# A change to a kernel

A Trainium2 kernel in raw Bass. Each change is traced through the code before it is run; then its result is given, and at the end why.

## The inputs

From the reference program:

~~~python
kernel_name = 'mk_conv_preact_d2_conv_nchw256_r4_79ef8e'
~~~

The reference program's inputs, by name, type and shape:

~~~text
x: float32 [8, 64, 16, 16]
L0_conv_Wq: float32 [64, 64]
L0_conv_Wk: float32 [64, 64]
L0_conv_Wv: float32 [64, 64]
L0_conv_off_w: float32 [144, 64, 3, 3]
L0_conv_off_b: float32 [144]
L0_conv_attn_w: float32 [72, 64, 3, 3]
L0_conv_attn_b: float32 [72]
L0_conv_Wo: float32 [64, 64]
L1_conv_p1_w: float32 [32, 64, 3, 3]
L1_conv_p1_b: float32 [32]
L1_conv_p2_w: float32 [32, 64, 3, 3]
L1_conv_p2_b: float32 [32]
L1_conv_p_w: float32 [64, 32, 3, 3]
L1_conv_p_gn_g: float32 [64]
L1_conv_p_gn_b: float32 [64]
L1_conv_c1_w: float32 [64, 64, 1, 1]
L1_conv_gn1_g: float32 [64]
L1_conv_gn1_b: float32 [64]
L1_conv_c2_w: float32 [64, 64, 3, 3]
L1_conv_c2_b: float32 [64]
~~~

## The kernel

This version passes the check below. Parts that the changes do not touch are left out, as marked.

~~~python
from contextlib import ExitStack
import numpy as np
import concourse.bass as bass
from concourse import mybir
ALU = mybir.AluOpType
ACT = mybir.ActivationFunctionType
F32 = mybir.dt.float32
F32R = mybir.dt.float32r
I32 = mybir.dt.int32
AX_X = mybir.AxisListType.X
N, C, H, W = 8, 64, 16, 16
HEADS, KS = 8, 3
K2 = KS * KS
HD = C // HEADS
CD = 32
P = 128
HALF = N // 2
DUO = 2
HW = H * W
PW = W + 2
NCH = 3 * K2 * HEADS
KHW = K2 * HEADS * W
EPS = 1e-5
LO_ROW = 32
STEP = 0.5 * (W - 1) * (2.0 / W)
CHUNKS = ((0, 2), (2, 4), (6, 4), (10, 4), (14, 2))
NC = len(CHUNKS)
XM = 4
CKM = K2 * XM * HEADS
CXM = XM * HEADS
CVM = XM * C
CONV_BANKS = ((1,), (0, 1), (0, 1), (0, 1), (0,))
WIN = 2
ND = 2 * WIN + 1
PADX = W - 1
VW = W + 2 * PADX
FULL = 2 * (W - 1) + 1
DYS = (0, -1, 1, -2, 2)
STEPS_X = ((-2, 4), (-2, 4), (-2, 4), (-1, 2), (-1, 2))
BASES = (-2, -2, -2, -1, -1)
STEP0 = (0, 4, 8, 12, 14)
BASE0 = 16
CELLS = 21
GROUPS = ((0, 8, 2), (8, 16, 5))
APPLY = ((0,), (1,), (2,), (3, 4))
TERMS = (4, 4, 4, 4, 5)
VCOLS = W + 3
PIECES = (0, 5, VCOLS)
RANGES = ((0, 5), (5, 10), (10, PW))
DVE_IMAGES = (N, N // 2, N)
LOW_TAPS = (0, 5, K2)
BEFORE = (0, 1, 2, 0, 0)
BETWEEN = (3, 2, 2, 0, 0)
WARM_LOAD, WARM_START, WARM_CHUNK = 11, 26, (0, 0, 0, 16, 10)
WARM_IN = (5, 4, 0)
PARTS = 3
G0, G_IN, G_C1, G_P, NORMS = 0, 1, 3, 5, 7
C_GB = 0
C_GD = C_GB + P
C_RAMP = C_GD + P
C_ID = C_RAMP + 2 * W - 1
NCONST = C_ID + P
def shape_constants():
    c = np.zeros((P, NCONST), np.float32)
    i = np.arange(P)
    c[i, C_ID + i] = 1
    same_group = (i[:, None] % C) // 2 == (i[None, :] % C) // 2
    c[:, C_GB:C_GB + P] = 0.5 * (same_group & (i[:, None] // C == i[None, :] // C))
    c[:, C_GD:C_GD + P] = c[:, C_GB:C_GB + P] * np.where(i[:, None] == i[None, :], 1, -1)
    c[:, C_RAMP:C_RAMP + 2 * W - 1] = np.arange(1 - W, W)
    return c
def build(nc, x, consts, w_off, w_v, off_bias, w_o, w12, b12, wp, wc1, wc2, vecs, out):
    with ExitStack() as ctx:
        def sb(name, shape, dt=F32):
            return ctx.enter_context(nc.sbuf_tensor(name, shape, dt))
        def sem(name):
            return ctx.enter_context(nc.semaphore(name))
        cst = sb("cst", [P, NCONST])
        x_b = sb("x_b", [P, HALF, HW])
        w12_s = sb("w12_s", [P, K2, C])
        wc1_s = sb("wc1_s", [P, C])
        wc2_s = sb("wc2_s", [P, K2, C])
        wp_s = sb("wp_s", [P, K2, 2, C])
        w_v_s = sb("w_v_s", [P, C])
        bias_s = sb("bias_s", [P, NCH])
        bias_r = sb("bias_r", [P, NCH], F32R)
        ones_r = sb("ones_r", [P, P], F32R)
        u = sb("u", [P, 3 * K2, W, HEADS])
        mod = sb("mod", [P, K2, W, HEADS])
        dist = sb("dist", [P, 2 * CKM])
        hat = sb("hat", [P, 2, ND, 2 * CKM])
        prod = sb("prod", [P, CELLS * CKM])
        cell_t = sb("cell_t", [P, 4, P])
        cell = sb("cell", [P, ND, CXM])
        vd = sb("vd", [P, ND, 2, VCOLS, C])
        part = sb("part", [P, PARTS, ND, CVM])
        comb_t = sb("comb_t", [P, W // 2, P])
        w_o_s = sb("w_o_s", [P, C])
        edge = sb("edge", [P, CKM])
        vmin = sb("vmin", [P, NC])
        vfar_sum = sb("vfar_sum", [P, NC])
        vflag = sb("vflag", [P, 2, NC])
        vtotal = sb("vtotal", [1, 1])
        vcount = sb("vcount", [1, 1], I32)
        ones = sb("ones", [P, 1])
        warm = sb("warm", [P, 1])
        pow_out = sb("pow_out", [P, 1])
        v, dv = vd[:, :, 0], vd[:, :, 1]
        lo_rows = slice(0, C)
        vfar = part[:, :, :, :].rearrange("p b d s -> p (b d s)")[:, 0:VW * C].rearrange("p (x c) -> p x c", c=C)
        fmove = sb("fmove", [P, 1])
        fcell = sb("fcell", [P, W * HEADS])
        hat_flat = hat[:, :, :, :].rearrange("p b d s -> p (b d s)")
        fdist = hat_flat[:, 0:2 * KHW].rearrange("p (a k q) -> p a k q", a=2, k=K2)
        fprod = hat_flat[:, 2 * KHW:3 * KHW].rearrange("p (k q) -> p k q", k=K2)
        fpart = hat_flat[:, 3 * KHW:3 * KHW + W * C].rearrange("p (x c) -> p x c", c=C)
        far_sum = prod[:, 0:W * C].rearrange("p (x c) -> p x c", c=C)
        far_t = prod[:, W * C:2 * W * C].rearrange("p (j q) -> p j q", q=P)
        vec_s = sb("vec_s", [P, 5])
        b12_s = sb("b12_s", [P, 1])
        bn = sb("bn", [P, NORMS, HALF, 6])
        mv = sb("mv", [P, NORMS, HALF, 2])
        sq = sb("sq", [P, NORMS, N])
        ab = sb("ab", [P, NORMS, 4, N])
        half_pow = sb("half_pow", [P, N])
        x1 = sb("x1", [P, HALF, HW])
        neg_b = sb("neg_b", [P, 1])
        w_raw = prod[0:C, 0:K2 * NCH].rearrange("p (t q) -> p t q", q=NCH)
        with ExitStack() as conv_scope:
            def conv_sb(name, shape, dt=F32R):
                return conv_scope.enter_context(nc.sbuf_tensor(name, shape, dt))
            g_t = conv_sb("g_t", [C, PW, PW, N], F32)
            g_pair = conv_sb("g_pair", [P, PW, PW, N])
            g_cross = conv_sb("g_cross", [P, PW, PW, N])
            w_pair = conv_sb("w_pair", [P, 2 * KS, NCH])
            w_v_pair = conv_sb("w_v_pair", [P, C])
            w_v_cross = conv_sb("w_v_cross", [P, C])
            w_cross = conv_sb("w_cross", [P, K2, NCH])
        g1 = sb("g1", [P, HALF, PW, PW])
        keep = sb("keep", [C, DUO * HW])
        r12, maxima = (v[lo_rows, i].rearrange("p x c -> p (x c)")[:, 0:HALF * HW].rearrange(
            "p (b r q) -> p b r q", b=2, r=2) for i in range(2))
        pooled = sb("pooled", [P, 2, PW, PW])
        c_aff = x_b
        pre = comb_t[:, :, :].rearrange("p j q -> p (j q)").rearrange("p (n q) -> p n q", q=HW)
        g2 = sb("g2", [P, HALF, PW, PW])
        u_flat = u[:, :, :, :].rearrange("p k x h -> p (k x h)")
        res, x1_b = (u_flat[:, i * HALF * HW:(i + 1) * HALF * HW].rearrange("p (n q) -> p n q", q=HW)
                     for i in range(2))
        psum = ctx.enter_context(nc.psum_tensor("bank", [P, 8, 512], F32))
        bank = [psum[:, i, :] for i in range(8)]
        comb_bank, cell_bank, y0_banks = bank[4], bank[5], bank[6:8]
        ld_x = [sem(f"ld_x{i}") for i in range(2)]
        ld_gb = sem("ld_gb")
        ld_cst = sem("ld_cst")
        pow_warm = sem("pow_warm")
        ld_w0 = [sem(f"ld_w0_{i}") for i in range(4)]
        ld_w12, ld_wp, ld_vec, ld_c = sem("ld_w12"), sem("ld_wp"), sem("ld_vec"), sem("ld_c")
        zeroed = sem("zeroed")
        bias_zero = sem("bias_zero")
        v_zero = sem("v_zero")
        w_high = sem("w_high")
        w_pair_ready = sem("w_pair_ready")
        w_split = sem("w_split")
        bias_high = sem("bias_high")
        bias_low = sem("bias_low")
        g_normed = sem("g_normed")
        g_shifted = sem("g_shifted")
        w_v_ready = sem("w_v_ready")
        g_high = sem("g_high")
        g_low = sem("g_low")
        g_copied = sem("g_copied")
        step = sem("step")
        stats_in = sem("stats_in")
        stats_ps = sem("stats_ps")
        var_ready = sem("var_ready")
        rstd_ready = sem("rstd_ready")
# ... lines 178 to 183 left out
        dv_ready = sem("dv_ready")
        moved = [[sem(f"moved{i}_{k}") for i in range(ND)] for k in range(2)]
        base_steps = sem("base_steps")
        off_ps = sem("off_ps")
# ... lines 188 to 196 left out
        part_ready = sem("part_ready")
        part_used = sem("part_used")
        flag_in = sem("flag_in")
        flag_ps = sem("flag_ps")
        flag_sb = sem("flag_sb")
        comb_ts = sem("comb_ts")
        y0_ps = sem("y0_ps")
# ... lines 204 to 232 left out
        v_dram = nc.dram_tensor("v_rows", [P + 2 * (H - 1) * N, W * C], F32, kind="Internal").ap()
# ... lines 234 to 236 left out
        lo, hi = slice(0, C), slice(C, P)
        def inner(tile, n0, n, part=slice(0, P)):
            return tile[part, n0:n0 + n, 1:H + 1, 1:W + 1]
        def rows_cols(ap):
            return ap.rearrange("p (y x) -> p y x", x=W)
        def group_stats(s):
            b, q = {G0: (7, 0), G_IN: (5, 0), G_IN + 1: (4, 0), G_C1: (2, HW), G_C1 + 1: (6, HW), G_P: (0, HW),
                    G_P + 1: (4, HW)}[s]
            return bank[b][:, q:q + 3 * HALF]
        def cell_blocks(c, g):
            q0, q1, _ = GROUPS[g]
            cols = (q1 - q0) * CHUNKS[c][1] * HEADS
            n = -(-cols // P)
            return n, cols // n, 2 * g, bank[(2, 3)[g]]
        def group_ps(c, g):
            q0, q1, _ = GROUPS[g]
            n = (q1 - q0) * CHUNKS[c][1] * HEADS
            return bank[3][:, 2 * P:2 * P + n] if g else cell_bank[:, 0:n]
        def cells_ps(c, i):
            cx = CHUNKS[c][1] * HEADS
            g = 0 if STEP0[i] < GROUPS[0][1] else 1
            q = STEP0[i] - GROUPS[g][0]
            return group_ps(c, g)[:, q * cx:(q + STEPS_X[i][1]) * cx]
        def base_sums(c, engine, queue):
            cx = CHUNKS[c][1] * HEADS
            taps = prod[:, 0:K2 * CELLS * cx].rearrange("p (k s) -> p k s", k=K2)[:, :, BASE0 * cx:CELLS * cx]
            done = 4 * c
            engine.tensor_tensor(taps[:, 0:4], taps[:, 0:4], taps[:, 4:8], ALU.add).then_inc(base_steps, 1)
            queue.wait_ge(base_steps, done + 1)
            engine.tensor_tensor(taps[:, 0:2], taps[:, 0:2], taps[:, 2:4], ALU.add).then_inc(base_steps, 1)
            queue.wait_ge(base_steps, done + 2)
            engine.tensor_tensor(taps[:, 0], taps[:, 0], taps[:, 1], ALU.add).then_inc(base_steps, 1)
            queue.wait_ge(base_steps, done + 3)
            engine.tensor_tensor(cell[:, :, 0:cx], taps[:, 0].rearrange("p (q s) -> p q s", s=cx),
                                 taps[:, 8].rearrange("p (q s) -> p q s", s=cx), ALU.add).then_inc(base_steps, 1)
        R12_BANK, C1_BANK, P_BANK, OUT_BANK = (0, 4), (2, 6), (0, 4), (2, 6)
        def pair_banks(b):
            return psum[:, b:b + 2, 0:HW]
        @block.sync
        def _(sp):
# ... lines 277 to 290 left out
            def row_parts(i):
                d = DYS[i] * N
                return (slice(0, P - d), slice(d, P)) if d > 0 else (slice(-d, P), slice(0, P + d))
            sp.wait_ge(v_zero, 2)
            sp.wait_ge(dv_zero, 1)
            for k, copied in enumerate((1, 4)):
                sp.wait_ge(v_ready, copied)
                sp.wait_ge(dv_ready, k + 1)
                for i in range(1, ND):
                    dst, src = row_parts(i)
                    at = BASES[i] - BASES[0]
# ... lines 302 to 309 left out
            for half in range(2):
                for k in range(2):
                    rows = slice(half * C + k * CD, half * C + (k + 1) * CD)
                    sp.dma_start(wp_s[rows, :, k, :], wp).then_inc(ld_wp, 16)
            sp.wait_ge(flag_sb, 1)
            count = sp.value_load(vcount[0:1, 0:1], min_val=0, max_val=2 * NC * P)
            with sp.If(count > 0):
                sp.wait_ge(far_row_done, 1)
# ... lines 318 to 334 left out
        def _(pool):
# ... lines 336 to 346 left out
            def rstd(s, cols):
                pool.wait_ge(var_ready, s + 1)
                nc.gpsimd.tensor_tensor(ab[:, s, 2, 0:cols], ab[:, s, 1, 0:cols], half_pow[:, 0:cols],
                                        ALU.pow).then_inc(rstd_ready, 1)
            rstd(G0, HALF)
            def borders_and_mask():
                pool.wait_ge(off_ps, NC)
                nc.gpsimd.memset(keep[:, :], 1.0).then_inc(keep_ready, 1)
                pool.wait_ge(keep_ready, 1)
                nc.gpsimd.memset(keep[:, :].rearrange("p (r i) -> p r i", i=W)[:, :, W - 1:W], 0.0)
                for padded in (g1, pooled, g2):
                    last = nc.gpsimd.memset(padded[:, :, :, :], 0.0)
                last.then_inc(borders, 1)
# ... lines 360 to 367 left out
            for c in range(NC):
                pool.wait_ge(prod_ready, ND * (c + 1))
                if c:
                    pool.wait_ge(part_ready, ND * c)
                base_sums(c, nc.gpsimd, pool)
                if c == NC - 2:
# ... lines 374 to 376 left out
        def image_parts(n, r):
            rows, m = (lo, hi)[n // HALF], n % HALF
            xa, xb = max(RANGES[r][0], 1), min(RANGES[r][1], W + 1)
            return (g_t[:, xa:xb, 1:H + 1, n].rearrange("p x y -> p y x"),
                    rows_cols(x_b[rows, m, :])[:, :, xa - 1:xb - 1],
                    ab[rows, G0, 2, m:m + 1], ab[rows, G0, 3, m:m + 1])
        @block.scalar
        def _(act):
# ... lines 385 to 401 left out
            def normalised(r):
                act.wait_ge(g_zero, 1)
                act.wait_ge(norm_ready, 1)
                for n in range(DVE_IMAGES[r], N):
                    to, image, scale, shift = image_parts(n, r)
                    nc.scalar.activation(to, image, ACT.Identity, bias=shift, scale=scale).then_inc(g_ready, 1)
            def copy_high(r):
                act.wait_ge(g_normed, r + 1)
                from_act = sum(N - n for n in DVE_IMAGES[0:r + 1])
                if from_act:
                    act.wait_ge(g_ready, from_act)
                xa, xb = RANGES[r]
                xl = max(xa, 1)
                nc.scalar.activation(g_pair[hi, xl - 1:xb - 1], g_t[:, xl:xb], ACT.Copy).then_inc(g_shifted, 1)
                nc.scalar.activation(g_cross[hi, xa:xb], g_t[:, xa:xb], ACT.Copy).then_inc(g_copied, 1)
            copy_high(0)
            normalised(1)
            copy_high(1)
            def copy_values(half):
                act.wait_ge(v_zero, 2)
                act.wait_ge(v_ps, half + 1)
                for b in range(2 * half, 2 * half + 2):
                    nc.scalar.activation(v[:, 0, 2 + 4 * b:2 + 4 * (b + 1), :],
                                         bank[4 + b][:, :].rearrange("p (x q) -> p x q", q=P)[:, :, 0:C],
                                         ACT.Copy).then_inc(v_ready, 1)
# ... lines 427 to 440 left out
            def sizes(c):
                w = CHUNKS[c][1]
                return w, K2 * w * HEADS
            def functions(c, part, i):
                w, ck = sizes(c)
                return hat[:, c % 2, i, part * ck:(part + 1) * ck].rearrange("p (k x h) -> p k x h", x=w, h=HEADS)
            def displacement(c, part):
                x0, w = CHUNKS[c]
                return u[:, part * K2:(part + 1) * K2, x0:x0 + w, :]
            def sizes_and_modulation(c):
                x0, w = CHUNKS[c]
                xs = slice(x0, x0 + w)
                act.wait_ge(u_ready, c + 1)
                nc.scalar.activation(mod[:, :, xs, :], u[:, 2 * K2:, xs, :], ACT.Sigmoid).then_inc(mod_ready, 1)
                nc.scalar.activation(dist[:, 0:2 * K2 * w * HEADS].rearrange("p (k x h) -> p k x h", x=w, h=HEADS),
                                     u[:, 0:2 * K2, xs, :], ACT.Abs, scale=STEP).then_inc(dist_done, 1)
                if c >= 2:
                    act.wait_ge(prod_ready, ND * (c - 1))
            def row_distances(c):
                for i in range(1, ND):
                    nc.scalar.activation(functions(c, 1, i), displacement(c, 1), ACT.Abs, bias=-float(DYS[i]),
                                         scale=STEP).then_inc(dist_done, 1)
            def short_of(c):
                for i in range(1, ND):
                    nc.scalar.activation(functions(c, 0, i), displacement(c, 0), ACT.Relu, bias=float(i - 2),
                                         scale=-STEP).then_inc(dist_done, 1)
            def row_hats(c):
                _, ck = sizes(c)
                act.wait_ge(dist_done, (2 * ND - 1) * c + ND)
                nc.scalar.activation(hat[:, c % 2, 0, 0:2 * ck], dist[:, 0:2 * ck], ACT.Relu, bias=1.0, scale=-1.0)
                nc.scalar.activation(hat[:, c % 2, 1:ND, ck:2 * ck], hat[:, c % 2, 1:ND, ck:2 * ck], ACT.Relu,
                                     bias=1.0, scale=-1.0).then_inc(hat_ready, 1)
            def steps_x(c):
                _, ck = sizes(c)
                act.wait_ge(dist_done, (2 * ND - 1) * (c + 1))
                nc.scalar.activation(hat[:, c % 2, 1:ND, 0:ck], hat[:, c % 2, 1:ND, 0:ck], ACT.Relu,
                                     bias=1.0, scale=-1.0).then_inc(hat_ready, 1)
                nc.scalar.activation(dist[:, 0:2 * ck], dist[:, 0:2 * ck], ACT.Relu, bias=-float(WIN),
                                     accum_out=vfar_sum[:, c:c + 1]).then_inc(far_test, 1)
            def copy_sums(c, g):
                n, size, b0, bank_ps = cell_blocks(c, g)
                act.wait_ge(tap_ps, len(GROUPS) * c + g + 1)
                if c:
                    act.wait_ge(cell_ps, len(GROUPS) * (c - 1) + g + 1)
                nc.scalar.activation(cell_t[0:size, b0:b0 + n, :],
                                     bank_ps[0:size, 0:n * P].rearrange("p (b q) -> p b q", q=P),
                                     ACT.Copy).then_inc(cell_ts, 1)
            def evacuate(c):
                x0, w = CHUNKS[c]
                act.wait_ge(part_used, ND * (c + 1))
                nc.scalar.activation(comb_t[:, x0 // 2:(x0 + w) // 2, :],
                                     comb_bank[:, 0:w * C].rearrange("p (j q) -> p j q", q=P),
                                     ACT.Copy).then_inc(comb_ts, 1)
# ... lines 494 to 520 left out
            def branches(g):
                act.wait_ge(r12_ps, g + 1)
                both = pair_banks(R12_BANK[g])
                if g:
                    act.wait_ge(scanned, 1)
                nc.scalar.activation(r12[:, 1], both[hi], ACT.Relu, bias=b12_s[hi, 0:1]).then_inc(r12_ready, 1)
                if g:
                    act.wait_ge(scanned, 2)
                nc.scalar.activation(r12[:, 0].rearrange("p r (x y) -> p r y x", y=H),
                                     both[lo].rearrange("p r (y x) -> p r y x", x=W), ACT.Relu,
                                     bias=b12_s[lo, 0:1]).then_inc(r12_ready, 1)
            def affine_c(g):
                act.wait_ge(norm_ready, g + 2)
                for r in range(2):
                    last = nc.scalar.activation(c_aff[:, DUO * g + r, :], pair_banks(C1_BANK[g])[:, r],
                                                ACT.Identity, bias=ab[:, G_C1 + g, 3, r:r + 1],
                                                scale=ab[:, G_C1 + g, 2, r:r + 1])
                last.then_inc(caff_ready, 1)
            def second_input(g):
                n = DUO * g
                act.wait_ge(pre_ready, n + 1)
                nc.scalar.activation(inner(g2, n, 1)[:, 0], rows_cols(pre[:, n, :]), ACT.Relu,
                                     bias=ab[:, G_P + g, 3, 0:1]).then_inc(g2_ready, 1)
# ... lines 544 to 557 left out
        def _(ve):
            steps = [0]
            def tick(ins):
                steps[0] += 1
                ins.then_inc(step, 1)
                return steps[0]
            def link(ins):
                ve.wait_ge(step, tick(ins))
            def norm_stats(s, views, loads=()):
                cols = len(views)
                for n, view in enumerate(views):
                    if loads and n % 2 == 0:
                        ve.wait_ge(loads[n // 2], 32)
                    last = nc.vector.bn_stats(bn[:, s, n, :], view)
                link(last)
                for n in range(cols):
                    last = nc.vector.bn_aggr(mv[:, s, n, :], bn[:, s, n, :])
                last.then_inc(stats_in, 1)
            def group_variance(s, cols=DUO):
                ve.wait_ge(stats_ps, s + 1)
                stat = group_stats(s)
                means, apart = stat[:, 0:2 * cols].rearrange("p (n t) -> p t n", t=2), stat[:, 2 * cols:3 * cols]
                link(nc.vector.tensor_copy(sq[:, s, 0:cols], apart))
                link(nc.vector.tensor_tensor(sq[:, s, 0:cols], apart, sq[:, s, 0:cols], ALU.mult))
                nc.vector.scalar_tensor_tensor(ab[:, s, 1, 0:cols], means[:, 1], EPS, sq[:, s, 0:cols],
                                               ALU.add, ALU.add).then_inc(var_ready, 1)
                link(nc.vector.tensor_copy(ab[:, s, 0, 0:cols], means[:, 0]))
            def affine(s, cols, gamma=None, beta=None, extra=None):
                ve.wait_ge(rstd_ready, s + 1)
                scale, shift = ab[:, s, 2, 0:cols], ab[:, s, 3, 0:cols]
                if gamma is not None:
                    link(nc.vector.tensor_scalar(scale, scale, gamma, None, ALU.mult))
                ins = nc.vector.scalar_tensor_tensor(shift, ab[:, s, 0, 0:cols], -1.0, scale, ALU.mult, ALU.mult)
                if beta is not None:
                    link(ins)
                    ins = nc.vector.tensor_scalar(shift, shift, beta, extra, ALU.add, ALU.add)
                ins.then_inc(norm_ready, 1)
            def far_displacements():
                def wait(n):
                    ve.wait_ge(far, n)
                def run(base, steps):
                    for j, ins in enumerate(steps):
                        ins().then_inc(far, 1)
                        wait(base + j + 1)
                    ve.sem_inc(far_runs, 1)
                    return base + len(steps)
# ... lines 604 to 606 left out
                def hat_steps(a, src, i):
                    t = fdist[:, a]
                    ramp = cst[:, bass.ds(C_RAMP + i, 1)]
                    return [lambda: nc.vector.tensor_copy(fmove[:, :], ramp),
                            lambda: nc.vector.tensor_scalar(t, src, STEP, fmove[:, 0:1], ALU.mult, ALU.subtract),
                            lambda: nc.vector.scalar_tensor_tensor(t, t, -1.0, t, ALU.mult, ALU.min),
                            lambda: nc.vector.tensor_scalar(t, t, 1.0, 0.0, ALU.add, ALU.max)]
                def row_steps(i):
                    return hat_steps(1, uy, i) + [
                        lambda: nc.vector.tensor_tensor(fdist[:, 1], fdist[:, 1], m, ALU.mult)]
                def cell_steps(i):
                    return hat_steps(0, ux, i) + [
                        lambda: nc.vector.tensor_tensor(fprod, fdist[:, 0], fdist[:, 1], ALU.mult),
                        lambda: nc.vector.tensor_reduce(fcell[:, :], fprod.rearrange("p k q -> p q k"),
                                                        AX_X, ALU.add),
                        lambda: nc.vector.tensor_tensor(
                            fpart.rearrange("p x (h e) -> p (x h) e", e=HD),
                            vfar[:, bass.ds(i, W), :].rearrange("p x (h e) -> p (x h) e", e=HD),
                            fcell[:, :].unsqueeze(2).to_broadcast([P, W * HEADS, HD]), ALU.mult),
                        lambda: nc.vector.tensor_tensor(far_sum, far_sum, fpart, ALU.add)]
                ROW, CELL = 5, 8
                per_row = ROW + FULL * CELL
                ve.wait_ge(part_used, ND * NC)
                first = run(0, [lambda: nc.vector.memset(vfar[:, :, :], 0.0),
                                lambda: nc.vector.memset(far_sum, 0.0)])
# ... lines 632 to 640 left out
                for b in range(2):
                    last = nc.vector.tensor_copy(far_t[:, b * W // 4:(b + 1) * W // 4, :],
                                                 bank[b][:, :].rearrange("p (j q) -> p j q", q=P))
                last.then_inc(far_ts, 1)
                ve.wait_ge(far_y, 1)
                for par in range(2):
                    add_input(par, 0, CHUNKS[-1][0] // 2).then_inc(far_added, 1)
                ve.wait_ge(far_added, 2)
            def add_input(par, j0, j1):
                def columns(t):
                    return t[:, :, :].rearrange("p n (y j a) -> p a j y n", a=2, j=W // 2)[:, par, j0:j1]
                return nc.vector.tensor_tensor(columns(x1), y0_banks[par][:, :].rearrange(
                    "p (j y n) -> p j y n", y=H, n=HALF)[:, j0:j1], columns(x_b), ALU.add)
            def residual(c):
                x0, w = CHUNKS[c]
                ve.wait_ge(y0_ps, c + 1)
                for par in range(2):
                    last = add_input(par, x0 // 2, (x0 + w) // 2)
                return last
            nc.vector.memset(g_t[:, :, :, :], 0.0).then_inc(g_zero, 1)
            norm_stats(G0, [x_b[:, n, :] for n in range(HALF)], ld_x)
            group_variance(G0, HALF)
# ... lines 663 to 668 left out
            nc.vector.tensor_copy(w_v_pair[lo, :], w_v_s[lo, :])
            link(nc.vector.tensor_copy(w_v_cross[:, :], w_v_s[:, :]))
            nc.vector.tensor_tensor(w_v_cross[hi, :], w_v_s[hi, :], w_v_cross[hi, :].bitcast(F32),
                                    ALU.subtract).then_inc(w_v_ready, 1)
# ... lines 673 to 675 left out
            from_act = 0
            for r, (xa, xb) in enumerate(RANGES):
                for n in range(DVE_IMAGES[r]):
                    to, image, scale, shift = image_parts(n, r)
                    last = nc.vector.tensor_scalar(to, image, scale, shift, ALU.mult, ALU.add)
                last.then_inc(g_normed, 1)
                from_act += N - DVE_IMAGES[r]
                ve.wait_ge(g_normed, r + 1)
                if from_act:
                    ve.wait_ge(g_ready, from_act)
                nc.vector.tensor_copy(g_pair[lo, xa:xb], g_t[:, xa:xb]).then_inc(g_high, 1)
                ve.wait_ge(g_high, r + 1)
                nc.vector.tensor_tensor(g_cross[lo, xa:xb], g_t[:, xa:xb], g_pair[lo, xa:xb].bitcast(F32),
                                        ALU.subtract).then_inc(g_low, 1)
                if r == 0:
# ... lines 691 to 695 left out
            def chunk(c):
                x0, w = CHUNKS[c]
                cx = w * HEADS
                ck = K2 * cx
                cv = w * C
                cells = prod[:, 0:K2 * CELLS * cx].rearrange("p (k q s) -> p q k s", k=K2, s=cx)
                bases = slice(BASE0, BASE0 + ND)
                def product(i):
                    at, n = STEPS_X[i]
                    base = cells[:, BASE0 + i:BASE0 + i + 1]
                    return nc.vector.tensor_tensor(
                        cells[:, STEP0[i]:STEP0[i] + n],
                        hat[:, c % 2, at + 3:at + 3 + n, 0:ck].rearrange("p d (k s) -> p d k s", s=cx),
                        base.to_broadcast([P, n, K2, cx]), ALU.mult)
                def weighted(to, kind, i, xa, n, stride, weights):
                    v0 = vd[:, i, kind, xa:xa + w, :]
                    moved_by = bass.AP(v0.tensor, v0.offset, [v0.ap[0], [stride, n], [HD, cx], [1, HD]])
                    return nc.vector.tensor_tensor(to.rearrange("p d (q e) -> p d q e", e=HD), moved_by,
                                                   weights.unsqueeze(3).to_broadcast([P, n, cx, HD]), ALU.mult)
                def next_part():
                    n = applied[0]
                    applied[0] += 1
                    if n >= PARTS:
                        ve.wait_ge(part_used, n - PARTS + 1)
                    return part[:, n % PARTS, :, 0:cv]
                def apply_bases():
                    to = next_part()
                    ve.wait_ge(base_steps, 4 * (c + 1))
                    last = weighted(to, 0, 0, x0, ND, 2 * VCOLS * C, cell[:, :, 0:cx])
                    last.then_inc(part_ready, 1)
                def apply_steps(rows):
                    to = next_part()
                    d = 0
                    for i in rows:
                        if c < 2 and i == 0:
                            ve.wait_ge(v_ready, (1, 4)[c])
                            ve.wait_ge(dv_ready, c + 1)
                        if c < 2 and i:
                            ve.wait_ge(moved[c][i], 16)
                        ve.wait_ge(cell_ps, len(GROUPS) * c + (1 if STEP0[i] < GROUPS[0][1] else 2))
                        at, n = STEPS_X[i]
                        last = weighted(to[:, d:d + n], 1, i, x0 + at + 2 - BASES[i] + BASES[0], n, C,
                                        cells_ps(c, i).rearrange("p (d q) -> p d q", d=n))
                        d += n
                    last.then_inc(part_ready, 1)
                ve.wait_ge(hat_ready, 2 * c + 1)
                ve.wait_ge(mod_ready, c + 1)
                if c:
                    ve.wait_ge(base_steps, 4 * c)
                made_bases = tick(nc.vector.tensor_tensor(
                    cells[:, bases], hat[:, c % 2, :, ck:2 * ck].rearrange("p d (k s) -> p d k s", s=cx),
                    mod[:, :, x0:x0 + w, :].rearrange("p k x h -> p k (x h)").unsqueeze(1).to_broadcast(
                        [P, ND, K2, cx]), ALU.mult))
                nc.vector.tensor_tensor_reduce(out=edge[:, 0:ck], in0=hat[:, c % 2, 0, 0:ck],
                                               in1=hat[:, c % 2, 0, ck:2 * ck], scale=1.0, scalar=2.0,
                                               op0=ALU.add, op1=ALU.min, accum_out=vmin[:, c:c + 1])
                ve.wait_ge(step, made_bases)
                ve.wait_ge(hat_ready, 2 * c + 2)
                for i in range(ND):
                    product(i).then_inc(prod_ready, 1)
                if c == NC - 1:
                    ve.wait_ge(prod_ready, ND * NC)
                    window_test()
                for m, rows in enumerate(APPLY):
                    if c and m == 2:
                        residual(c - 1)
                    apply_steps(rows)
                if c == NC - 1:
                    ve.wait_ge(flag_ps, 1)
                    link(nc.vector.tensor_reduce(vtotal[:, :], bank[1][0:1, 0:2 * NC], AX_X, ALU.add))
                    nc.vector.tensor_copy(vcount[:, :], vtotal[:, :]).then_inc(flag_sb, 1)
                apply_bases()
            def window_test():
                ve.wait_ge(far_test, NC)
                nc.vector.tensor_scalar(vflag[:, 0, :], vmin[:, :], 0.0, None, ALU.is_le)
                nc.vector.tensor_scalar(vflag[:, 1, :], vfar_sum[:, :], 0.0, None, ALU.is_gt).then_inc(flag_in, 1)
            for c in range(NC):
                chunk(c)
            ve.wait_ge(flag_sb, 1)
            count = ve.value_load(vcount[0:1, 0:1], min_val=0, max_val=2 * NC * P)
            with ve.If(count > 0):
                far_displacements()
            residual(NC - 1).then_inc(x1_ready, 1)
            def x1_stats(g):
                norm_stats(G_IN + g, [x1[:, DUO * g + j, :] for j in range(DUO)])
            def first_input(g):
                s = G_IN + g
                ve.wait_ge(rstd_ready, s + 1)
                for j in range(DUO):
                    n = DUO * g + j
                    nc.vector.tensor_scalar(inner(g1, n, 1)[:, 0], rows_cols(x1[:, n, :]), ab[:, s, 0, j:j + 1],
                                            ab[:, s, 2, j:j + 1], ALU.subtract, ALU.mult).then_inc(g1_ready, 1)
            ve.wait_ge(x1_ready, 1)
            x1_stats(0)
            group_variance(G_IN)
            x1_stats(1)
            ve.wait_ge(borders, 1)
            first_input(0)
            group_variance(G_IN + 1)
            first_input(1)
            ve.wait_ge(ld_vec, 32)
            nc.vector.tensor_scalar(neg_b[:, :], vec_s[:, 4:5], -1.0, None, ALU.mult).then_inc(neg_ready, 1)
            def c1_stats(g):
                ve.wait_ge(c_ps, g + 1)
                norm_stats(G_C1 + g, [pair_banks(C1_BANK[g])[:, r] for r in range(2)])
            def reverse(ap):
                n = ap.ap[-1][1]
                return bass.AP(ap.tensor, ap.offset + n - 1, [ap.ap[0], [-1, n]])
            def pools(g):
                for k, b in enumerate((1, 0)):
                    ve.wait_ge(r12_ready, 2 * g + k + 1)
                    nc.vector.tensor_tensor_scan(reverse(maxima[:, b].rearrange("p r q -> p (r q)")),
                                                 reverse(keep[:, :]),
                                                 reverse(r12[:, b].rearrange("p r q -> p (r q)")), 0.0,
                                                 ALU.mult, ALU.max).then_inc(scanned, 1)
                ve.wait_ge(scanned, 2 * (g + 1))
                for r, rows in enumerate((lo, hi)):
                    nc.vector.tensor_tensor(pooled[rows, g, 1:H + 1, 1:W + 1],
                                            maxima[:, 0, r].rearrange("p (x y) -> p y x", y=H),
                                            rows_cols(maxima[:, 1, r]), ALU.add).then_inc(pooled_ready, 1)
            def p_stats(g):
                ve.wait_ge(p_ps, g + 1)
                norm_stats(G_P + g, [pair_banks(P_BANK[g])[:, r] for r in range(2)])
            def c1_affine(g):
                affine(G_C1 + g, DUO, vec_s[:, 2:3], vec_s[:, 3:4], vec_s[:, 1:2])
            def both_branches(g):
# ... lines 822 to 825 left out
                for r in range(2):
                    nc.vector.scalar_tensor_tensor(pre[:, DUO * g + r, :], pair_banks(P_BANK[g])[:, r],
                                                   ab[:, s, 2, r:r + 1], c_aff[:, DUO * g + r, :], ALU.mult,
                                                   ALU.add).then_inc(pre_ready, 1)
                n = DUO * g + 1
                ve.wait_ge(pre_ready, n + 1)
                nc.vector.tensor_scalar(inner(g2, n, 1)[:, 0], rows_cols(pre[:, n, :]), ab[:, s, 3, 1:2], 0.0,
                                        ALU.add, ALU.max).then_inc(g2_half, 1)
            def results(g):
                ve.wait_ge(o_ps, g + 1)
                for k in range(DUO):
                    n = DUO * g + k
                    nc.vector.scalar_tensor_tensor(res[:, n, :], pair_banks(OUT_BANK[g])[:, k], neg_b[:, 0:1],
                                                   x1_b[:, n, :], ALU.max, ALU.add).then_inc(res_ready, 1)
            c1_stats(0)
            pools(0)
# ... lines 842 to 858 left out
        def _(pe):
            ident = cst[:, C_ID:C_ID + P]
            def group_mean(s, cols=DUO):
                pe.wait_ge(stats_in, s + 1)
                stat = group_stats(s)
                nc.tensor.matmul(stat[:, 0:2 * cols], cst[:, C_GB:C_GB + P],
                                 mv[:, s, 0:cols, :].rearrange("p n t -> p (n t)"), start=True, stop=True)
                nc.tensor.matmul(stat[:, 2 * cols:3 * cols], cst[:, C_GD:C_GD + P], mv[:, s, 0:cols, 0], start=True,
                                 stop=True).then_inc(stats_ps, 1)
            def keep_warm(n, ps):
                for _ in range(n):
                    nc.tensor.matmul(ps.rearrange("p (a q) -> p a q", q=P), ones_r[:, :],
                                     ones_r[:, :].unsqueeze(1).to_broadcast([P, 4, P]), start=True, stop=True)
            pe.wait_ge(zeroed, 2)
            keep_warm(WARM_LOAD, bank[0][:, :])
            pe.wait_ge(ld_gb, 16)
            group_mean(G0, HALF)
            keep_warm(WARM_START, bank[0][:, :])
            def values(half):
                pe.wait_ge(w_v_ready, 1)
                for ready in (g_low, g_copied, g_shifted):
                    pe.wait_ge(ready, len(RANGES) - 1 + half)
                for x in range(half * W // 2, (half + 1) * W // 2):
                    for src, w in ((g_pair, w_v_pair), (g_cross, w_v_cross)):
                        last = nc.tensor.matmul(bank[4 + x // 4][:, (x % 4) * P:(x % 4 + 1) * P].rearrange(
                            "p (a c) -> p a c", c=C), src[:, x + 1, 1:H + 1, :].rearrange("p y n -> p (y n)"),
                            w[:, :].unsqueeze(1).to_broadcast([P, 2, C]), start=(src is g_pair),
                            stop=(src is g_cross))
                last.then_inc(v_ps, 1)
            def column_ps(c, j):
                if c == 0:
                    return bank[1 + j][:, j * NCH:(j + 1) * NCH]
                return bank[CONV_BANKS[c][j // 2]][:, (j % 2) * NCH:(j % 2 + 1) * NCH]
            def ranges_for(x):
                return 1 + sum(xb <= min(x + KS, PW - 1) for _, xb in RANGES)
            def pair_taps(c, j):
                x = CHUNKS[c][0] + j
                for ready in (g_high, g_shifted):
                    pe.wait_ge(ready, ranges_for(x))
                if c and j == (2 if c == 1 else 0):
                    pe.wait_ge(u_ready, c)
                for t in range(2 * KS):
                    ky, single = t // 2, t % 2
                    nc.tensor.matmul(column_ps(c, j), g_pair[:, x + 2 * single, ky:ky + H, :].rearrange("p y n -> p (y n)"),
                                     w_pair[:, t, :], start=(t == 0), stop=False)
            def cross_taps(c, j):
                x = CHUNKS[c][0] + j
                for ready in (g_low, g_copied):
                    pe.wait_ge(ready, ranges_for(x))
                for t in range(K2):
                    ky, kx = t // KS, t % KS
                    if c == 0 and t in LOW_TAPS:
                        pe.wait_ge(w_split, LOW_TAPS.index(t) + 1)
                    nc.tensor.matmul(column_ps(c, j), g_cross[:, x + kx, ky:ky + H, :].rearrange("p y n -> p (y n)"),
                                     w_cross[:, t, :], start=False, stop=False)
                if c == 0:
                    pe.wait_ge(bias_low, 1)
                last = nc.tensor.matmul(column_ps(c, j), ones_r[:, :], bias_r[:, :], start=False, stop=True)
                if j == CHUNKS[c][1] - 1:
                    last.then_inc(off_ps, 1)
            def conv_column(c, j):
                pair_taps(c, j)
                cross_taps(c, j)
            def tap_sum(c, g):
                q0, _, rows = GROUPS[g]
                n, size, _, out_ps = cell_blocks(c, g)
                cx = CHUNKS[c][1] * HEADS
                pe.wait_ge(prod_ready, ND * c + rows)
                for b in range(n):
                    for t in range(K2):
                        at = (t * CELLS + q0) * cx + b * size
                        last = nc.tensor.matmul(out_ps[0:size, b * P:(b + 1) * P], prod[:, at:at + size], ident,
                                                start=(b == 0 and t == 0), stop=(b == n - 1 and t == K2 - 1),
                                                is_transpose=True)
                last.then_inc(tap_ps, 1)
            def cells_back(c, g):
                n, size, b0, _ = cell_blocks(c, g)
                pe.wait_ge(cell_ts, len(GROUPS) * c + g + 1)
                out_ps = group_ps(c, g)
                for b in range(n):
                    last = nc.tensor.transpose(out_ps[:, b * size:(b + 1) * size], cell_t[0:size, b0 + b, :],
                                               cst[0:size, C_ID:C_ID + size])
                last.then_inc(cell_ps, 1)
            def row_sum(c, m):
                w, nd = CHUNKS[c][1], TERMS[m]
                n = ND * c + m
                pe.wait_ge(part_ready, n + 1)
                for d in range(nd):
                    for j in range(w // 2):
                        last = nc.tensor.matmul(comb_bank[:, j * P:(j + 1) * P], part[:, n % PARTS, d, j * P:(j + 1) * P], ident,
                                                start=(m == 0 and d == 0 and j == 0),
                                                stop=(m == ND - 1 and d == nd - 1 and j == w // 2 - 1),
                                                is_transpose=True)
                last.then_inc(part_used, 1)
            def project(out_banks, src, j0, j1, done):
                for par in range(2):
                    rows = slice(par * C, (par + 1) * C)
                    for half in range(2):
                        last = nc.tensor.matmul(
                            out_banks[par][half * C:(half + 1) * C, j0 * C:j1 * C], w_o_s[rows, :],
                            src[rows, j0:j1, :].rearrange("p j (y n) -> p j y n", n=N)[
                                :, :, :, half * HALF:(half + 1) * HALF], start=True, stop=True)
                last.then_inc(done, 1)
            def y0(c):
                x0, w = CHUNKS[c]
                pe.wait_ge(comb_ts, c + 1)
                project(y0_banks, comb_t, x0 // 2, (x0 + w) // 2, y0_ps)
            pe.wait_ge(w_pair_ready, 2)
            pe.wait_ge(ld_cst, 16)
            for j in range(CHUNKS[0][1]):
                pair_taps(0, j)
            for j in range(CHUNKS[0][1]):
                cross_taps(0, j)
            for half in range(2):
                for j in range(2 * half, 2 * half + 2):
                    conv_column(1, j)
                values(half)
            pe.wait_ge(v_ready, 4)
            pe.wait_ge(ld_w0[3], 16)
            pending = [(c, j) for c in range(2, NC) for j in range(CHUNKS[c][1])]
            for c in range(NC):
                for k in range(BEFORE[c]):
                    conv_column(*pending.pop(0))
                if WARM_CHUNK[c]:
                    pe.wait_ge(u_ready, NC)
                    keep_warm(WARM_CHUNK[c], bank[0][:, :])
                tap_sum(c, 0)
                if c:
                    y0(c - 1)
                cells_back(c, 0)
                tap_sum(c, 1)
                cells_back(c, 1)
                if c == NC - 1:
                    pe.wait_ge(flag_in, 1)
                    nc.tensor.matmul(bank[1][0:1, 0:2 * NC], ones[:, :],
                                     vflag[:, :, :].rearrange("p a c -> p (a c)"), start=True,
                                     stop=True).then_inc(flag_ps, 1)
                for m in range(ND):
                    if m < BETWEEN[c]:
                        conv_column(*pending.pop(0))
                    if c == NC - 1 and m == ND - 1:
                        pe.wait_ge(flag_sb, 1)
                        count = pe.value_load(vcount[0:1, 0:1], min_val=0, max_val=2 * NC * P)
                    row_sum(c, m)
            y0(NC - 1)
            with pe.If(count > 0):
                pe.wait_ge(far_ts, 1)
                for j in range(W // 2):
                    last = nc.tensor.transpose(bank[j // 4][:, (j % 4) * P:(j % 4 + 1) * P],
                                               far_sum[:, 2 * j:2 * j + 2, :].rearrange("p x c -> p (x c)"), ident)
                last.then_inc(far_tp, 1)
                pe.wait_ge(far_ts, 2)
                project(y0_banks, far_t, 0, W // 2, far_y)
            keep_warm(WARM_IN[0], bank[0][:, :])
            group_mean(G_IN)
            keep_warm(WARM_IN[1], bank[0][:, :])
            group_mean(G_IN + 1)
            keep_warm(WARM_IN[2], bank[0][:, :])
            def image(ap):
                return ap.rearrange("p (y x) -> p y x", x=W)
            def window(tile, rows, n, t):
                ky, kx = t // KS, t % KS
                return tile[rows, n, ky:ky + H, kx:kx + W]
            def branch_conv(g, between):
                for t in range(K2):
                    if t in between:
                        group_mean(between[t])
                    for r, rows in enumerate((lo, hi)):
                        for b in range(2):
                            for k in range(2):
                                cols = slice(b * C + k * CD, b * C + (k + 1) * CD)
                                last = nc.tensor.matmul(image(bank[R12_BANK[g] + r][cols, 0:HW]),
                                                        w12_s[rows, t, b * CD:(b + 1) * CD],
                                                        window(g1, rows, DUO * g + k, t),
                                                        start=(t == 0), stop=(t == K2 - 1))
                last.then_inc(r12_ps, 1)
            def skip_conv(g):
                for r, rows in enumerate((lo, hi)):
                    for k in range(2):
                        last = nc.tensor.matmul(image(bank[C1_BANK[g] + r][k * C:(k + 1) * C, 0:HW]), wc1_s[rows, :],
                                                window(g1, rows, DUO * g + k, K2 // 2), start=True, stop=True)
                last.then_inc(c_ps, 1)
            def pool_conv(g, between):
                pe.wait_ge(pooled_ready, 2 * (g + 1))
                for t in range(K2):
                    if t in between:
                        group_mean(between[t])
                    for r, rows in enumerate((lo, hi)):
                        for k in range(2):
                            last = nc.tensor.matmul(image(bank[P_BANK[g] + r][k * C:(k + 1) * C, 0:HW]),
                                                    wp_s[rows, t, k, :], window(pooled, rows, g, t),
                                                    start=(t == 0), stop=(t == K2 - 1))
                last.then_inc(p_ps, 1)
            def out_conv(g, between):
                pe.wait_ge(g2_ready, g + 1)
                pe.wait_ge(g2_half, g + 1)
                for t in range(K2):
                    if t in between:
                        group_mean(between[t])
                    for k, rows in enumerate((lo, hi)):
                        for r in range(2):
                            last = nc.tensor.matmul(image(bank[OUT_BANK[g] + k][r * C:(r + 1) * C, 0:HW]),
                                                    wc2_s[rows, t, :], window(g2, rows, DUO * g + r, t),
                                                    start=(t == 0), stop=(t == K2 - 1))
                last.then_inc(o_ps, 1)
# ... lines 1064 to 1066 left out
            for g in range(2):
                pe.wait_ge(g1_ready, DUO * (g + 1))
                branch_conv(g, {4: G_C1} if g else {})
                skip_conv(g)
            pool_conv(0, {})
# ... lines 1072 to 1074 left out
_LAYOUT = ("x", "consts", "w_off", "w_v", "off_bias", "w_o", "w12", "b12", "wp", "wc1", "wc2", "vecs")
def kernel(**inputs):
# ... lines 1077 to 1083 left out
    def by_tap(off, attn):
        off = off.reshape((HEADS, K2, 2) + off.shape[1:])
        attn = attn.reshape((1, HEADS, K2) + attn.shape[1:])
        both = _np.concatenate([_np.moveaxis(off, 2, 0), attn])
        return _np.swapaxes(both, 1, 2).reshape((NCH,) + attn.shape[3:])
# ... lines 1089 to 1103 left out
    for name in _LAYOUT:
        t = _np.ascontiguousarray(arrays[name])
        feed[f"in_{name}"] = t
        args.append(nc.dram_tensor(f"in_{name}", t.shape, _mybir.dt.from_np(t.dtype), kind="ExternalInput").ap())
    args.append(nc.dram_tensor("out_0", (N, C, H, W), F32, kind="ExternalOutput").ap())
# ... lines 1109 to 1111 left out
~~~

## The check

Each version is built for the chip and then run in the instruction-level simulator with its race detector on. The run must end, and the outputs must be finite and agree with the reference within bounds. A version can fail by a data race, a semaphore race, a deadlock, NaN or inf, wrong values, a read of memory that it has not written, or a refusal by the build. The simulator fills memory that was never written with NaN and refuses most reads of bytes that still belong to an earlier tile. The race detector takes semaphore waits and drains, with what follows from them, as order. Queue order serves between TensorE's matmuls and transposes, except in the row-tile case below; on another engine it does not order a compute instruction's write after an earlier compute instruction's read, whatever the distance. It also counts as data races, when nothing orders them, two engines on one PSUM bank and 32-partition quadrant, reads included; two matmuls from different row tiles of one tiling mode into one bank and quadrant; and two Pool instructions in which different Q7 cores both read or both write the same 16 partitions, the cores being counted from each operand's start partition. A wait on an engine's compute instruction covers its earlier compute instructions. Most reads of SBUF or PSUM bytes last written under another tensor's name are refused, padding included.

## Change 1, to the kernel above

~~~diff
--- before.py
+++ after.py
@@ -42,8 +42,8 @@
 BASE0 = 16
 CELLS = 21
 GROUPS = ((0, 8, 2), (8, 16, 5))
-APPLY = ((0,), (1,), (2,), (3, 4))
-TERMS = (4, 4, 4, 4, 5)
+APPLY = ((0,), (1,), (), (3, 4), (2,))
+TERMS = (4, 4, 5, 4, 4)
 VCOLS = W + 3
 PIECES = (0, 5, VCOLS)
 RANGES = ((0, 5), (5, 10), (10, PW))
@@ -53,7 +53,7 @@
 BETWEEN = (3, 2, 2, 0, 0)
 WARM_LOAD, WARM_START, WARM_CHUNK = 11, 26, (0, 0, 0, 16, 10)
 WARM_IN = (5, 4, 0)
-PARTS = 3
+PARTS = 5
 G0, G_IN, G_C1, G_P, NORMS = 0, 1, 3, 5, 7
 C_GB = 0
 C_GD = C_GB + P
@@ -125,11 +125,12 @@
         half_pow = sb("half_pow", [P, N])
         x1 = sb("x1", [P, HALF, HW])
         neg_b = sb("neg_b", [P, 1])
+        g_t = part[0:C, :, :, :].rearrange("p b d s -> p (b d s)")[:, 0:PW * PW * N].rearrange(
+            "p (x y n) -> p x y n", x=PW, y=PW)
         w_raw = prod[0:C, 0:K2 * NCH].rearrange("p (t q) -> p t q", q=NCH)
         with ExitStack() as conv_scope:
             def conv_sb(name, shape, dt=F32R):
                 return conv_scope.enter_context(nc.sbuf_tensor(name, shape, dt))
-            g_t = conv_sb("g_t", [C, PW, PW, N], F32)
             g_pair = conv_sb("g_pair", [P, PW, PW, N])
             g_cross = conv_sb("g_cross", [P, PW, PW, N])
             w_pair = conv_sb("w_pair", [P, 2 * KS, NCH])
@@ -759,12 +760,14 @@
                 for m, rows in enumerate(APPLY):
                     if c and m == 2:
                         residual(c - 1)
-                    apply_steps(rows)
-                if c == NC - 1:
-                    ve.wait_ge(flag_ps, 1)
-                    link(nc.vector.tensor_reduce(vtotal[:, :], bank[1][0:1, 0:2 * NC], AX_X, ALU.add))
-                    nc.vector.tensor_copy(vcount[:, :], vtotal[:, :]).then_inc(flag_sb, 1)
-                apply_bases()
+                    if c == NC - 1 and m == ND - 1:
+                        ve.wait_ge(flag_ps, 1)
+                        link(nc.vector.tensor_reduce(vtotal[:, :], bank[1][0:1, 0:2 * NC], AX_X, ALU.add))
+                        nc.vector.tensor_copy(vcount[:, :], vtotal[:, :]).then_inc(flag_sb, 1)
+                    if rows:
+                        apply_steps(rows)
+                    else:
+                        apply_bases()
             def window_test():
                 ve.wait_ge(far_test, NC)
                 nc.vector.tensor_scalar(vflag[:, 0, :], vmin[:, :], 0.0, None, ALU.is_le)
~~~

### Trace

1. The hunks, in order.
- `APPLY` becomes `((0,), (1,), (), (3, 4), (2,))` and `TERMS` becomes `(4, 4, 5, 4, 4)`: the order of the five parts in each chunk.
- `PARTS` 3 to 5: slots of `part`, used by `next_part`, `row_sum` and `vfar`.
- `g_t` becomes a view of `part[0:C]`, and its own tensor in `conv_scope` goes.
- In `chunk`, the flag reduction moves inside the loop at m == ND - 1, and the empty entry calls `apply_bases()` at m = 2.

2. Shapes of the parts. m=0 writes 4 terms (i=0) and m=1 writes 4 (i=1). m=2 writes ND = 5 from the bases, m=3 writes 2+2, and m=4 writes 4 (i=2). `nd = TERMS[m]` gives 4, 4, 5, 4, 4, so `row_sum` reads exactly the rows written. The start flag stays at m=0, d=0, and the stop flag is now at m=4, d=3. Closed by the counts.

3. Space. `part` was 3·5·256·4 = 15360 bytes and is now 25600, a growth of 10240. `g_t` took 18·18·8·4 = 10368 inside the conv scope. The conv scope without it is 10368+10368+5184+256+256+7776 = 34208. The tensors that reuse it are g1 5184, keep 2048, pooled 2592 and g2 5184, or 15008 in all, below the conv scope. The peak therefore falls by 128 bytes.

4. The bytes of `g_t`. A slot is 1280 floats and `g_t` is 2592, so it covers slots 0 and 1 and 32 floats of slot 2, on partitions 0-63. Can a `part` write land while `g_t` is still read? The first is n=0, slot 0, in `apply_steps((0,))` of chunk 0, behind `ve.wait_ge(cell_ps, ...)` with value 1. PE raises that in `cells_back(0, 0)`, after `values(1)`, which waited on `g_low`, `g_copied` and `g_shifted` at 3. These cover the last ACT copies from `g_t` and the last DVE subtraction with its earlier copies. The write is ordered after every printed read. The name is `part` for both uses, and the memset of `g_t` writes the bytes first. Closed by the `values(1)` waits.

5. What now lies under g1, keep, pooled and g2? They overlay `g_pair` and part of `g_cross`, where before the first 10368 bytes were `g_t`. `borders_and_mask` waits `off_ps` at NC, which is raised after PE's last convolution, and the `values` matmuls come before that on PE. The ACT and DVE writers of those tensors come before PE's waits. Closed.

6. Slots with PARTS = 5. n=0..4 take slots 0..4 without a wait. n=5 waits `part_used` 1, which `row_sum(0, 0)` raises, the reader of slot 0. n=12 waits 8, the reader n=7 of slot 2. n=24 waits 20, reader n=19 of slot 4. `vfar` needs 46·64 = 2944 floats out of 6400 and is zeroed after `part_used` 25. Closed.

7. PSUM order. Bank 3 is now last read by DVE at m=4 (i=2) instead of m=3. `tap_sum(c+1, 1)` writes bank 3 after `prod_ready` 5(c+1)+5, and those products are issued on DVE after chunk c. The check says that a wait on an engine's compute instruction covers its earlier compute instructions. Bank 1 on the last chunk is read by DVE after `flag_ps`, as the moved lines still wait for it. Closed.

8. Deadlock question: does `apply_bases` at m=2 wait for something that comes later? It needs `base_steps` 4(c+1). Pool needs `prod_ready` 5(c+1) and, for c>0, `part_ready` 5c; both are reached before m=0 of chunk c. The flag lines still come before the n=24 part, and PE waits `flag_sb` only ahead of `row_sum(4, 4)`. `residual(c-1)` needs `y0_ps` c, issued by PE before `cells_back(c, 0)`. No cycle in the printed lines.

9. What does `apply_bases` read, and under which waits? Its operand is `weighted(to, 0, 0, x0, ND, 2 * VCOLS * C, cell[:, :, 0:cx])`. The access pattern begins at `vd[:, 0, 0, x0]` and takes ND = 5 steps of 2·19·64 = 2432 elements, which is one i of `vd`. It therefore reads kind 0 of i = 0, 1, 2, 3 and 4. For c=0 that is columns 0 and 1; for c=1, columns 2 to 5.

10. Who writes kind 0 for i ≥ 1? ACT's `copy_values` writes `v[:, 0, ...]` only. The SP loop `for i in range(1, ND):` with `dst, src = row_parts(i)` moves rows for each i. The semaphores are `moved[k][i]`, and `apply_steps` waits on them at 16. The DMA lines 302-309 are left out, but the row shifts `DYS[i] * N` are needed by kind 0 as by kind 1, and no printed line other than this loop can fill those rows.

11. Are the waits inside `apply_bases`? It waits only `part_used` (through `next_part`) and `base_steps`. Before the change all of `APPLY` ran first, so `if c < 2 and i: ve.wait_ge(moved[c][i], 16)` had passed for i = 1, 2, 3 and 4. Now, at m=2 of chunk 0, DVE has passed `v_ready` 1, `dv_ready` 1 and `moved[0][1]` only. `moved[0][3]` and `moved[0][4]` come at m=3, and `moved[0][2]` at m=4.

12. Does another route cover them? `base_steps` comes from Pool, whose printed waits are `prod_ready` and `part_ready`, both from DVE. `cell_ps` comes from PE, whose inputs are `prod` and `cell_t`, and no printed PE wait names `moved`. `moved[0][1]` does not cover the moves for i = 2, 3 and 4, which the SP loop issues after the one for i = 1. So DVE reads `vd[:, 2..4, 0]` in chunk 0 with nothing ordering it after the DMA writes. In chunk 1 the same holds for `moved[1][2..4]`.

13. Which form does the failure take? `sp.wait_ge(v_zero, 2)` shows zeroing ahead of the moves, so stale bytes are probably zeros rather than NaN. If the transfers lose the race the sums would be wrong, but the missing order itself is reported by the detector.

14. Weighing. The `g_t` overlay, the riskiest-looking access, is closed by `values(1)` and `cell_ps`. The certain fault is `apply_bases` at m=2 of chunk 0 reading rows for i = 2, 3 and 4 ahead of the waits on `moved[0][2..4]`, a race between DVE reads and DMA writes on every schedule. Wrong values would be a consequence and rank below it. The forecast is a data race.

Verdict before the run: it fails with a data race (chance of passing: 4 in 100).

### Result

The version failed with a data race.

~~~text
RaceCondition: Single-core race (core 0)
READ(vd) without proper synchronization with prior op WRITE(vd) that updates moved2_0 to 16, but this READ only waited on moved2_0 >= 0. The prior op is SDMA packets on HWDGE queue of SP (qSPDynamicHW) engines 0,1,2,3,4,5,6,7,8,9,10,11,12,13,14 (#13 on engine 0).
Prior Instruction I-70 :  SP DMACopy out=[dt.float32@vd_set+4864:[[12160, 120], [1216, 2], [1, 320]]] in=[dt.float32@vd_set+97280:[[12160, 120], [1216, 2], [1, 320]]] queue=qSPDynamicHW mode=Copy oob_is_err=True cce_op=AluOpType.bypass single_packet=False ant_dge_precooked=False  update:S[moved2_0]+=16
Current Instruction I-516 : DVE TensorTensor wait:S[base_steps]>=4 out=[dt.float32@part_set+2560:[[6400, 128], [256, 5], [1, 128]]] in=[dt.float32@vd_set:[[12160, 128], [2432, 5], [1, 128]], dt.float32@cell_set:[[160, 128], [32, 5], [1, 16], [0, 8]]] op=AluOpType.mult  update:S[part_ready]++1
~~~

## Trying a fix

Steps 9 to 12 found this: DVE's `I-516`, waiting on `base_steps` 4, reads `vd` while SP's `I-70`, the `i = 2` move into offset 4864, is covered only by `moved2_0 >= 0`. `apply_bases` must itself wait for `moved[c][1..4]` in chunks 0 and 1.

~~~diff
--- before.py
+++ after.py
@@ -723,4 +723,7 @@
                     to = next_part()
                     ve.wait_ge(base_steps, 4 * (c + 1))
+                    if c < 2:
+                        for i in range(1, ND):
+                            ve.wait_ge(moved[c][i], 16)
                     last = weighted(to, 0, 0, x0, ND, 2 * VCOLS * C, cell[:, :, 0:cx])
                     last.then_inc(part_ready, 1)
~~~

The full count 16 on each `moved[c][i]` puts the base read after every row move, in chunk 0 and in chunk 1, so the race closes. The moves need only `v_ready`, `dv_ready` and the zeroing, none of which follows a later part, so no cycle arises. Part order, slots and space stay as changed. The remaining risk is a left-out line that uses `part` or `g_t` early, which looks small. Chance of passing: 90 in 100.

The patched version passed the check.

The run confirms that the added waits remove the race and that nothing else fails in the check; the patched version was not run on a chip. The patch cures the fault. The bases part at m = 2 needs these moves for its own read. The part at m = 3 reads no `i = 2` row, yet in chunks 0 and 1 it now also comes after the `i = 2` move. The forecast's "The moves need only" is a guess at left-out SP lines.

## Why change 1 failed

The deciding rule is in the Trainium skill's DMA page: of the counts on a DMA's semaphore only the full 16 says that its data landed, and completion is not FIFO per issuing engine. Before the change, `apply_bases()` came after every `apply_steps` of its chunk, so it inherited their waits. A chip could read unmoved rows too (not run).

The trace in hindsight. The forecast was right, by the true cause. Steps 9 to 12 decided it.

False: in step 12, Pool's "printed waits are `prod_ready` and `part_ready`"; Pool also has printed waits on `var_ready`, `off_ps`, `keep_ready` and `base_steps`. None of them names `moved`, so the finding stands.

Step 10 rested on left-out DMA lines; for i = 2 of chunk 0 the message settles it, since that move writes both kinds. For i = 3, 4 and for chunk 1 the race is likely, by the code. Step 13's stale zeros are not shown by any run. The pass of the patched version agrees with closing the `part` overlay of `g_t` and the slot waits.

To carry over. When a change moves a consumer ahead of other work on its engine, list the waits that this work made on its behalf. Check that each buffer slice it strides over is still ordered after the full count of the DMA that wrote it, by its own wait or by one from which that count follows.
